# A change to a kernel

A Trainium2 kernel in Tile for eight cores. Each change is traced through the code before it is run; then its result is given, and at the end why.

## The inputs

From the reference program:

~~~python
kernel_name = 'mk_seq_postln_d1_jaxref_r8_00c926'
~~~

The reference program's inputs, by name, type and shape, before any split over the cores:

~~~text
L0_attn_src: bfloat16 [4, 1024, 128]
L0_attn_ln1_g: bfloat16 [128]
L0_attn_ln1_b: bfloat16 [128]
L0_attn_ln2_g: bfloat16 [128]
L0_attn_ln2_b: bfloat16 [128]
L0_attn_W1: bfloat16 [128, 512]
L0_attn_b1: bfloat16 [512]
L0_attn_W2: bfloat16 [512, 128]
L0_attn_b2: bfloat16 [128]
L0_ffn_w_q: bfloat16 [128, 2048]
L0_ffn_bn_gamma: bfloat16 [2048]
L0_ffn_bn_beta: bfloat16 [2048]
L0_ffn_keys: bfloat16 [8, 32, 2, 128]
L0_ffn_down_embed: bfloat16 [1024, 128]
L0_ffn_up_embed: bfloat16 [1024, 128]
~~~

## The kernel

This version passes the check below.

~~~python
import numpy as np
import ml_dtypes
import concourse.bass as bass
import concourse.tile as tile
from concourse import mybir
ACT = mybir.ActivationFunctionType
ALU = mybir.AluOpType
AX = mybir.AxisListType
F32 = mybir.dt.float32
BF16 = mybir.dt.bfloat16
I32 = mybir.dt.int32
NEG = -1.0e9
BIG = 3.0e38
THRESH_BITS = int(np.float32(300.0).view(np.int32))
ET = mybir.EngineType
EPS = 1e-5
def input_shard_spec():
    return {"L0_attn_src": (("core_a", "core_b"), None, None)}
def _table():
    p = np.arange(128)
    q64, k = np.arange(64), np.arange(128)
    band2 = np.where((k[:, None] >= q64[None]) & (k[:, None] <= q64[None] + 64), BIG, 0.0)
    q32, k96 = np.arange(32), np.arange(96)
    band1 = np.where((k96[None] >= q32[:, None]) & (k96[None] <= q32[:, None] + 64), 0.0, NEG)
    tabs = []
    for half in range(2):
        cols = {}
        cols["hm"] = ((p[:, None] // 8) % 4 == np.arange(4)[None]).astype(np.float32)
        cols["i32"] = (p[:, None] % 32 == q32[None]).astype(np.float32)
        cols["neg"] = -np.ones((128, 128))
        m0, m7 = band2.copy(), band2.copy()
        n0, n15 = band1.copy(), band1.copy()
        if half == 0:
            m0[:32] = 0
            n0[:, :32] = NEG
        else:
            m7[96:] = 0
            n15[:, 64:] = NEG
        cols["mkT"] = np.concatenate(
            [np.tile(np.where(x.T[32 * c2:32 * c2 + 32] > 0, 0.0, NEG), (4, 1)) for x in (m0, band2, m7) for c2 in range(2)], 1)
        cols["blk"] = (p[:, None] // 8 == p[None] // 8).astype(np.float32)
        cols["ones"] = np.ones((128, 128))
        cols["iota"] = np.broadcast_to(np.arange(32)[None], (128, 32))
        cols["i64"] = (p[:, None] % 64 == q64[None]).astype(np.float32)
        cols["ab"] = np.repeat(p[:, None] // 64 == np.arange(2)[None], 128, 1).astype(np.float32)
        cols["mk2"] = np.concatenate([m0, band2, band2, band2, band2, m7], 1)
        cols["mk1"] = np.concatenate([np.tile(x, (4, 1)) for x in (n0, band1, n15)], 1)
        off, o, parts = {}, 0, []
        for n, v in cols.items():
            off[n] = (o, o + v.shape[1])
            o += v.shape[1]
            parts.append(v)
        tabs.append(np.concatenate(parts, 1))
    return np.concatenate(tabs, 0).astype(ml_dtypes.bfloat16), off
def bc(ap, axis, n):
    ap = ap.unsqueeze(axis)
    shp = list(ap.shape)
    shp[axis] = n
    return ap.broadcast_to(shp)
def kernel(tc, ins, outs):
    nc = tc.nc
    groups = [list(range(8))]
    out = outs[0]
    src = ins["L0_attn_src"][0, :, :]
    tab, coff = _table()
    tab_d = nc.inline_tensor(tab, name="cst_tab")
    id_d = nc.inline_tensor(np.eye(128).astype(ml_dtypes.bfloat16), name="cst_id")
    iota_d = nc.inline_tensor(np.broadcast_to(np.arange(32, dtype=np.int32)[None], (128, 32)).copy(), name="cst_iota")
    idf_d = nc.inline_tensor(np.eye(128, dtype=np.float32), name="cst_idf")
    from contextlib import ExitStack
    es = ExitStack()
    with es:
        sb = es.enter_context(tc.tile_pool(name="sb", bufs=1))
        wk = es.enter_context(tc.tile_pool(name="wk", bufs=2))
        pa = es.enter_context(tc.tile_pool(name="pa", bufs=7, space=bass.MemoryType.PSUM))
        pf = pa
        pp = es.enter_context(tc.tile_pool(name="pp", bufs=1, space=bass.MemoryType.PSUM))
        def bank(pool, name, dt=F32):
            return pool.tile([128, 512 if dt == F32 else 1024], dt, name=name, tag="t")
        pid = nc.sync.partition_id()
        half = pid % 2
        def rows(start, n):
            return src[bass.ds(start, n), :]
        vw = sb.tile([128, 8, 128], BF16, name="vw")
        ca_ = coff["mkT"][1]
        C = sb.tile([128, ca_], BF16, name="C")
        C2 = sb.tile([128, tab.shape[1] - ca_], BF16, name="C2")
        ident = sb.tile([128, 128], BF16, name="ident")
        srcn = sb.tile([128, 4, 128], BF16, name="srcn")
        nc.gpsimd.dma_start(ident[:], id_d[:])
        nc.gpsimd.dma_start(vw[0:32, 0, :], src[480:512, :])
        nc.gpsimd.dma_start(vw[96:128, 7, :], src[512:544, :])
        nc.sync.dma_start(vw[:, 2:8:2, :], rows(half * 512 + 96, 384).rearrange("(w p) d -> p w d", p=128))
        nc.sync.dma_start(vw[32:128, 0, :], rows(half * 512, 96))
        nc.sync.dma_start(vw[0:96, 7, :], rows(half * 512 + 416, 96))
        nc.sync.dma_start(C[:], tab_d[bass.ds(half * 128, 128), 0:ca_])
        nc.sync.dma_start(vw[:, 1:7:2, :], rows(half * 512 + 32, 384).rearrange("(w p) d -> p w d", p=128))
        nc.sync.dma_start(srcn[:], rows(half * 512, 512).rearrange("(a p) d -> p a d", p=128))
        nc.scalar.preload_act_table_set("natural_log_exp_and_others")
        par = sb.tile([38, 128], BF16, name="par")
        for n, o, k in (("attn_b1", 0, 4), ("ffn_bn_gamma", 4, 16), ("ffn_bn_beta", 20, 16), ("attn_ln1_g", 36, 1), ("attn_ln1_b", 37, 1)):
            nc.gpsimd.dma_start(par[o:o + k, :], ins["L0_" + n][:].rearrange("(a p) -> a p", p=128))
        w1 = sb.tile([128, 512], BF16, name="w1")
        nc.sync.dma_start(w1[:], ins["L0_attn_W1"][:, :])
        w2 = sb.tile([128, 4, 128], BF16, name="w2")
        nc.sync.dma_start(w2[:], ins["L0_attn_W2"][:, :].rearrange("(a p) d -> p a d", p=128))
        lnp = sb.tile([128, 5, 128], BF16, name="lnp")
        for i, n in enumerate(["ln1_g", "ln1_b", "ln2_g", "ln2_b", "b2"]):
            nc.gpsimd.dma_start(lnp[:, i, :], ins["L0_attn_" + n][:].partition_broadcast(128))
        nc.sync.dma_start(C2[:], tab_d[bass.ds(half * 128, 128), ca_:])
        wq = sb.tile([128, 2048], BF16, name="wq")
        nc.sync.dma_start(wq[:], ins["L0_ffn_w_q"][:, :])
        kyl = sb.tile([128, 2, 2, 128], BF16, name="kyl")
        nc.sync.dma_start(kyl[:], ins["L0_ffn_keys"][:, :, :, :].rearrange("(b h) k p d -> (h k) b p d", b=2))
        dnl = sb.tile([128, 8, 128], BF16, name="dnl")
        nc.sync.dma_start(dnl[:], ins["L0_ffn_down_embed"][:, :].rearrange("(a p) d -> p a d", p=128))
        upr = sb.tile([128, 32, 128], BF16, name="upr")
        for q in range(4):
            nc.sync.dma_start(upr[32 * q:32 * q + 32], ins["L0_ffn_up_embed"][:, :].rearrange("(i j) d -> i j d", j=32))
        ioi = sb.tile([128, 32], I32, name="ioi")
        nc.gpsimd.dma_start(ioi[:], iota_d[:])
        idf = sb.tile([128, 128], F32, name="idf")
        nc.gpsimd.dma_start(idf[:], idf_d[:])
        eps = sb.tile([128, 1], F32, name="eps")
        nc.vector.memset(eps[:], EPS)
        def c(n):
            lo, hi = coff[n]
            return C[:, lo:hi] if hi <= ca_ else C2[:, lo - ca_:hi - ca_]
        xt = sb.tile([128, 576], BF16, name="xt")
        xm = sb.tile([128, 4, 576], BF16, name="xm")
        tp = bank(pa, "tp", BF16)
        for i in range(4):
            nc.tensor.transpose(tp[:, 128 * i:128 * i + 128], vw[:, 2 * i, :], ident[:])
        nc.tensor.transpose(tp[:, 512:640], vw[:, 7, :], ident[:])
        xm2 = sb.tile([128, 4, 512], BF16, name="xm2")
        for lo, hi in ((0, 320), (320, 576)):
            if lo == 0:
                nc.vector.tensor_copy(xt[:, 0:320], tp[:, 0:320])
            else:
                nc.scalar.copy(xt[:, 320:512], tp[:, 320:512])
                nc.scalar.copy(xt[:, 512:576], tp[:, 576:640])
            for m in range(4):
                nc.vector.tensor_scalar(xm[:, m, lo:hi], xt[:, lo:hi], c("hm")[:, m:m + 1], None, ALU.mult)
            ql, qh = max(lo, 32), min(hi, 544)
            nc.vector.tensor_tensor(xm2[:, :, ql - 32:qh - 32], xm[:, :, ql:qh], xm[:, :, ql:qh], ALU.mult)
        v1 = sb.tile([128, 8, 16, 9], BF16, name="v1")
        nc.gpsimd.memset(v1[:, :, :, 8:9], 1.0)
        nc.gpsimd.tensor_copy(v1[:, :, :, 0:8], vw[:].rearrange("p w (h d) -> p w h d", d=8))
        mk1 = c("mk1").rearrange("p (v k) -> p v k", v=3)
        mk2 = c("mk2").rearrange("p (v f) -> p v f", v=3)
        pvt = {}
        Pt = {}
        nmt = {}
        mkT = c("mkT").rearrange("p (v c k) -> p v c k", v=3, c=2)
        def scores(units):
            bk = {u: bank(pa, "s2") for u in units}
            def mm(u, o, lhsT, rhs, start, stop):
                nc.tensor.matmul(o, lhsT=lhsT, rhs=rhs, start=start, stop=stop, tile_position=(32 * u[1], 0))
            for u in units:
                pr, g = u
                r = slice(32 * g, 32 * g + 32)
                mm(u, bk[u][:], c("neg")[r, :], xm2[r, :, 128 * pr:128 * pr + 128], True, False)
            for c2 in range(2):
                for u in units:
                    pr, g = u
                    r = slice(32 * g, 32 * g + 32)
                    o = bk[u][:].rearrange("p (m a c q) -> p (m a) c q", m=4, a=2, c=2)[:, :, c2]
                    if pr in (1, 2):
                        mm(u, o, mkT[r, 1, c2, :], bc(c("i32")[r, :], 1, 8), False, False)
                    else:
                        o = bk[u][:].rearrange("p (m a c q) -> p a c m q", m=4, a=2, c=2)
                        for ab in range(2):
                            v = 0 if (pr, ab) == (0, 0) else (2 if (pr, ab) == (3, 1) else 1)
                            mm(u, o[:, ab, c2], mkT[r, v, c2, :], bc(c("i32")[r, :], 1, 4), False, False)
            for ab in range(2):
                for u in units:
                    pr, g = u
                    r = slice(32 * g, 32 * g + 32)
                    i = 2 * pr + ab
                    o = bk[u][:].rearrange("p (m a q) -> p a m q", m=4, a=2)[:, ab]
                    mm(u, o, xt[r, 64 * i:64 * i + 128], xm[r, :, 64 * i + 32:64 * i + 96], False, ab == 1)
            for u in units:
                pr, g = u
                if pr not in Pt:
                    Pt[pr] = wk.tile([128, 16, 128], BF16, name="P", tag="P")
                nc.scalar.activation(Pt[pr][:, 4 * g:4 * g + 4, :].rearrange("p m f -> p (m f)"), bk[u][:], ACT.Exp)
        def pvmm(pr, P):
            if pr // 2 not in pvt:
                pvt[pr // 2] = bank(pp, "pv")
            pv = pvt[pr // 2][:, 0:288].rearrange("p (a h e) -> p a h e", a=2, h=16)
            for h in range(16):
                for ab in range(2):
                    nc.tensor.matmul(
                        pv[64 * ab:64 * ab + 64, pr % 2, h, :], lhsT=P[:, h, 64 * ab:64 * ab + 64], rhs=v1[:, 2 * pr + ab, h, :],
                        start=True, stop=True)
        def pass1(pr):
            nm = wk.tile([128, 16], BF16, name="nm", tag="nm")
            r2 = wk.tile([128, 16, 64], BF16, name="r2", tag="r2", bufs=3)
            for g in range(4):
                r = slice(32 * g, 32 * g + 32)
                s1 = bank(pa, "s1")
                for cc in range(4):
                    t = 4 * pr + cc
                    v = 0 if t == 0 else (2 if t == 15 else 1)
                    nc.tensor.matmul(
                        s1[32 * cc:32 * cc + 32, 0:384], lhsT=c("i32")[r, :], rhs=bc(mk1[r, v, :], 1, 4),
                        start=True, stop=False, tile_position=(32 * g, 32 * cc))
                for cc in range(4):
                    t = 4 * pr + cc
                    nc.tensor.matmul(
                        s1[32 * cc:32 * cc + 32, 0:384], lhsT=xt[r, 32 * t + 32:32 * t + 64], rhs=xm[r, :, 32 * t:32 * t + 96],
                        start=False, stop=True, tile_position=(32 * g, 32 * cc))
                nc.vector.tensor_reduce(
                    nm[:, 4 * g:4 * g + 4], s1[:, 0:384].rearrange("p (m k) -> p m k", m=4), AX.X, ALU.max, negate=True)
                if g % 2:
                    hs = slice(4 * g - 4, 4 * g + 4)
                    nc.gpsimd.tensor_tensor(r2[:, hs, :], bc(nm[:, hs], 2, 64), bc(c("i64"), 1, 8), ALU.mult)
            nmt[pr] = r2
        def pass2(pr):
            r2 = nmt[pr]
            v = 0 if pr == 0 else (2 if pr == 3 else 1)
            P = wk.tile([128, 16, 128], BF16, name="P", tag="P")
            for gg in range(2):
                s2 = [bank(pa, "s2") for _ in range(2)]
                for ab in range(2):
                    i = 2 * pr + ab
                    for g_ in range(2):
                        g = 2 * gg + g_
                        r = slice(32 * g, 32 * g + 32)
                        o = s2[g_][:].rearrange("p (m a q) -> p a m q", m=4, a=2)[:, ab]
                        nc.tensor.matmul(o, lhsT=xt[r, 64 * i:64 * i + 128], rhs=xm[r, :, 64 * i + 32:64 * i + 96],
                                         start=True, stop=False, tile_position=(32 * g, 0))
                    for g_ in range(2):
                        g = 2 * gg + g_
                        o = s2[g_][:].rearrange("p (m a q) -> p a m q", m=4, a=2)[:, ab]
                        nc.tensor.matmul(o, lhsT=c("ab")[:, 128 * ab:128 * ab + 128], rhs=r2[:, 4 * g:4 * g + 4, :],
                                         start=False, stop=True)
                for g_ in range(2):
                    g = 2 * gg + g_
                    nc.scalar.activation(P[:, 4 * g:4 * g + 4, :].rearrange("p m f -> p (m f)"), s2[g_][:], ACT.Exp)
                hs = slice(8 * gg, 8 * gg + 8)
                nc.vector.tensor_tensor(P[:, hs, :], P[:, hs, :], bc(mk2[:, v, :], 1, 8), ALU.min)
            pvmm(pr, P)
        parT = sb.tile([128, 38], F32, name="parT")
        parTb = sb.tile([128, 38], BF16, name="parTb")
        w1s = sb.tile([128, 512], BF16, name="w1s")
        b1p = sb.tile([128, 4], F32, name="b1p")
        lb1b2 = sb.tile([128, 128], F32, name="lb1b2")
        srcb = sb.tile([128, 4, 128], F32, name="srcb")
        def params():
            tpp = bank(pf, "tpp", BF16)
            nc.tensor.transpose(tpp[:, 0:38], par[:], ident[0:38, 0:38])
            nc.scalar.copy(parT[:], tpp[:, 0:38])
            nc.vector.tensor_copy(parTb[:], tpp[:, 0:38])
            nc.vector.tensor_scalar(w1s[:], w1[:], parT[:, 36:37], None, ALU.mult)
            bp1 = bank(pf, "bp1")
            for b in range(4):
                nc.tensor.matmul(bp1[:, b:b + 1], lhsT=w1[:, 128 * b:128 * b + 128], rhs=parTb[:, 37:38], start=True, stop=True)
            nc.vector.tensor_tensor(b1p[:], bp1[:, 0:4], parT[:, 0:4], ALU.add)
            nc.gpsimd.tensor_tensor(lb1b2[:], lnp[:, 1, :], lnp[:, 4, :], ALU.add)
            nc.gpsimd.tensor_tensor(srcb[:], srcn[:], bc(lnp[:, 3, :], 1, 4), ALU.add)
        def ln_stats(views, np_=128):
            n = len(views)
            st = wk.tile([128, 4, 6], F32, name="st", tag="st", bufs=4)
            mv = wk.tile([128, 4, 2], F32, name="mv", tag="mv", bufs=4)
            rs = wk.tile([128, 4], F32, name="rs", tag="rs", bufs=4)
            for i, z in enumerate(views):
                nc.vector.bn_stats(st[0:np_, i, :], z)
            for i in range(n):
                nc.vector.bn_aggr(mv[0:np_, i, :], st[0:np_, i, :])
            nc.scalar.activation(rs[0:np_, 0:n], mv[0:np_, 0:n, 1], ACT.Ln, bias=eps[0:np_, :])
            nc.scalar.activation(rs[0:np_, 0:n], rs[0:np_, 0:n], ACT.Exp, scale=-0.5)
            return mv, rs
        xb = sb.tile([128, 4, 129], BF16, name="xb")
        nc.gpsimd.memset(xb[:, :, 128:129], 1.0)
        xT = sb.tile([128, 512], BF16, name="xT")
        def ffn_steps(hf):
            pv = pvt[hf][:, 0:288].rearrange("p (g e) -> p g e", e=9)
            rec = wk.tile([128, 32], F32, name="rec", tag="rec")
            nc.vector.reciprocal(rec[:], pv[:, :, 8])
            at = wk.tile([128, 32, 8], F32, name="at", tag="at")
            nc.vector.tensor_tensor(at[:], pv[:, :, 0:8], bc(rec[:], 2, 8), ALU.mult)
            rr = wk.tile([128, 2, 128], F32, name="rr", tag="rr")
            nc.vector.tensor_tensor(
                rr[:].rearrange("p a d -> p (a d)"), at[:].rearrange("p h d -> p (h d)"),
                srcn[:, 2 * hf:2 * hf + 2, :].rearrange("p a d -> p (a d)"), ALU.add)
            mv, rs = ln_stats([rr[:, k, :] for k in range(2)])
            nb = wk.tile([128, 2, 128], BF16, name="nb", tag="nb")
            for k in range(2):
                nc.vector.tensor_scalar(nb[:, k, :], rr[:, k, :], mv[:, k, 0:1], rs[:, k:k + 1], ALU.subtract, ALU.mult)
            yield
            tx = bank(pf, "tx", BF16)
            for k in range(2):
                nc.tensor.transpose(tx[:, 128 * k:128 * k + 128], nb[:, k, :], ident[:])
            x1T = wk.tile([128, 256], BF16, name="x1T", tag="x1T")
            nc.scalar.copy(x1T[:], tx[:, 0:256])
            yield
            hT = wk.tile([128, 4, 256], BF16, name="hT", tag="hT")
            for b2 in range(2):
                hp = bank(pf, "hp")
                for b_ in range(2):
                    b = 2 * b2 + b_
                    nc.tensor.matmul(hp[:, 256 * b_:256 * b_ + 256], lhsT=w1s[:, 128 * b:128 * b + 128], rhs=x1T[:], start=True, stop=True)
                for b_ in range(2):
                    b = 2 * b2 + b_
                    nc.scalar.activation(hT[:, b, :], hp[:, 256 * b_:256 * b_ + 256], ACT.Relu, bias=b1p[:, b:b + 1])
            nf = wk.tile([128, 2, 128], F32, name="nf", tag="nf")
            x1r = wk.tile([128, 2, 128], F32, name="x1r", tag="x1r")
            for k in range(2):
                nc.vector.scalar_tensor_tensor(nf[:, k, :], rr[:, k, :], mv[:, k, 0:1], lnp[:, 0, :], ALU.subtract, ALU.mult)
                nc.vector.scalar_tensor_tensor(x1r[:, k, :], nf[:, k, :], rs[:, k:k + 1], lb1b2[:], ALU.mult, ALU.add)
            yield
            fp = bank(pf, "fp")
            for k in range(2):
                for b in range(4):
                    nc.tensor.matmul(fp[:, 128 * k:128 * k + 128], lhsT=hT[:, b, 128 * k:128 * k + 128], rhs=w2[:, b, :], start=(b == 0), stop=(b == 3))
            yy = wk.tile([128, 2, 128], F32, name="yy", tag="yy")
            nc.vector.tensor_tensor(yy[:].rearrange("p a d -> p (a d)"), fp[:, 0:256], x1r[:].rearrange("p a d -> p (a d)"), ALU.add)
            mv, rs = ln_stats([yy[:, k, :] for k in range(2)])
            yield
            n2 = wk.tile([128, 2, 128], F32, name="n2", tag="n2")
            zz = wk.tile([128, 2, 128], F32, name="zz", tag="zz")
            for k in range(2):
                nc.vector.scalar_tensor_tensor(n2[:, k, :], yy[:, k, :], mv[:, k, 0:1], lnp[:, 2, :], ALU.subtract, ALU.mult)
            for k in range(2):
                nc.vector.scalar_tensor_tensor(zz[:, k, :], n2[:, k, :], rs[:, k:k + 1], srcb[:, 2 * hf + k, :], ALU.mult, ALU.add)
            mv, rs = ln_stats([zz[:, k, :] for k in range(2)])
            yield
            tx2 = bank(pf, "tx2", BF16)
            for k in range(2):
                nc.vector.tensor_scalar(xb[:, 2 * hf + k, 0:128], zz[:, k, :], mv[:, k, 0:1], rs[:, k:k + 1], ALU.subtract, ALU.mult)
                nc.tensor.transpose(tx2[:, 128 * k:128 * k + 128], xb[:, 2 * hf + k, 0:128], ident[:])
            nc.scalar.copy(xT[:, 256 * hf:256 * hf + 256], tx2[:, 0:256])
        fl = sb.tile([128, 4], F32, name="fl")
        flr = sb.tile([1, 1], F32, name="flr")
        def flag():
            xsq = sb.tile([128, 576], BF16, name="xsq")
            nc.scalar.activation(xsq[:], xt[:], ACT.Square)
            for k, (lo, hi) in enumerate(((0, 512), (512, 576))):
                nb_ = bank(pa, "nrm")
                nc.tensor.matmul(nb_[:, 0:hi - lo], lhsT=c("blk"), rhs=xsq[:, lo:hi], start=True, stop=True)
                nc.vector.tensor_reduce(fl[:, k:k + 1], nb_[:, 0:hi - lo], AX.X, ALU.max)
            nc.vector.tensor_tensor(fl[:, 2:3], fl[:, 0:1], fl[:, 1:2], ALU.max)
            ft = bank(pa, "ft")
            nc.tensor.transpose(ft[0:1, 0:128], fl[:, 2:3], idf[:])
            nc.vector.tensor_reduce(flr[:], ft[0:1, 0:128], AX.X, ALU.max)
        def ffn(hf):
            for _ in ffn_steps(hf):
                pass
        us = [(pr, g) for pr in range(4) for g in range(4)]
        for n in range(0, 16, 3):
            scores(us[n:n + 3])
            for pr in range(4):
                if n < 4 * pr + 4 <= n + 3:
                    pvmm(pr, Pt[pr])
        params()
        f0, f1 = ffn_steps(0), ffn_steps(1)
        for f in (f0, f0, f0, f1, f0, f1, f0, f1, f0, f1, f1, f1):
            next(f, None)
        flag()
        tc.mark_branch_hint_location("fb", "LikelyTaken", engines=[ET.PE, ET.Activation, ET.DVE, ET.Pool])
        big = nc.values_load(flr[:].bitcast(I32), engines=[ET.PE, ET.Activation, ET.DVE, ET.Pool],
                             skip_runtime_bounds_check_because="only compared with a constant, never an address")
        with tc.If(big > THRESH_BITS, label="fb"):
            pvt.clear()
            for hf in range(2):
                pass1(2 * hf)
                pass1(2 * hf + 1)
                pass2(2 * hf)
                pass2(2 * hf + 1)
                ffn(hf)
        cp = bank(pf, "cp")
        for T in range(4):
            nc.tensor.matmul(cp[:, 0:129], lhsT=xb[:, T, 0:128], rhs=xb[:, T, :], start=(T == 0), stop=(T == 3))
        cb = sb.tile([128, 128], BF16, name="cb")
        mx = sb.tile([128, 1], BF16, name="mx")
        nc.scalar.mul(cb[:], cp[:, 0:128], 1.0 / 4096)
        nc.vector.tensor_scalar(mx[:], cp[:, 128:129], 1.0 / 4096, None, ALU.mult)
        zw = sb.tile([128, 2048], BF16, name="zw")
        sp = bank(pp, "sp")
        for n in range(4):
            yp = bank(pa, "yp")
            o = 512 * n
            nc.tensor.matmul(yp[:], lhsT=cb[:], rhs=wq[:, o:o + 512], start=True, stop=True)
            nc.vector.tensor_tensor(zw[:, o:o + 512], yp[:], wq[:, o:o + 512], ALU.mult)
        for ph in range(16):
            nc.tensor.matmul(sp[:, 16 + ph:17 + ph], lhsT=wq[:, 128 * ph:128 * ph + 128], rhs=mx[:], start=True, stop=True)
        for ph in range(16):
            nc.tensor.matmul(sp[:, ph:ph + 1], lhsT=zw[:, 128 * ph:128 * ph + 128], rhs=c("ones")[:, 0:1], start=True, stop=True)
        stn = sb.tile([128, 32], F32, name="stn")
        nc.vector.tensor_copy(stn[:], sp[:, 0:32])
        stp = bank(pf, "stp")
        nc.tensor.transpose(stp[0:32, 0:128], stn[:], idf[:])
        stl = sb.tile([32, 128], F32, name="stl")
        nc.vector.tensor_copy(stl[:], stp[0:32, 0:128])
        sta = sb.tile([32, 8, 128], F32, name="sta")
        with tc.collective(replica_groups=groups, shared_outs=[sta[:]], sems=1) as cc:
            (recv,) = cc.sems
            inc = cc.remote_dma_broadcast_einops(sta[:], stl[:], remote_sem=recv, repeat="R p f -> S p R f")
            cc.wait_inc(recv, inc, acquire=[sta[:]])
        wqT = sb.tile([128, 16, 128], BF16, name="wqT")
        for n in range(2):
            tw = bank(pa, "tw", BF16)
            for k in range(8):
                ph = 8 * n + k
                nc.tensor.transpose(tw[:, 128 * k:128 * k + 128], wq[:, 128 * ph:128 * ph + 128], ident[:])
            nc.scalar.copy(wqT[:, 8 * n:8 * n + 8, :].rearrange("p a b -> p (a b)"), tw[:])
        kT = sb.tile([128, 2, 8, 32], BF16, name="kT")
        tk = bank(pa, "tk", BF16)
        for b in range(2):
            for p in range(2):
                o = 256 * p + 128 * b
                nc.tensor.transpose(tk[:, o:o + 128], kyl[:, b, p, :], ident[:])
        nc.vector.tensor_copy(kT[:].rearrange("p a h k -> p (a h k)"), tk[:, 0:512])
        dT = sb.tile([128, 32, 32], BF16, name="dT")
        td = bank(pa, "td", BF16)
        for a in range(8):
            nc.tensor.transpose(td[:, 128 * a:128 * a + 128], dnl[:, a, :], ident[:])
        nc.vector.tensor_copy(dT[:].rearrange("p j i -> p i j"), td[:].rearrange("p (i j) -> p i j", j=32))
        spt = bank(pp, "spt")
        for r in range(8):
            nc.tensor.matmul(spt[:, 0:32], lhsT=sta[:, r, :], rhs=idf[0:32, 0:32], start=(r == 0), stop=(r == 7))
        va = sb.tile([128, 16], F32, name="va")
        bst = sb.tile([128, 32], F32, name="bst")
        nc.vector.tensor_copy(bst[:], spt[:, 0:32])
        nc.vector.tensor_tensor(va[:], bst[:, 16:32], bst[:, 16:32], ALU.mult)
        nc.vector.tensor_tensor(va[:], bst[:, 0:16], va[:], ALU.subtract)
        nc.vector.tensor_scalar(va[:], va[:], 0.0, None, ALU.max)
        nc.scalar.activation(va[:], va[:], ACT.Ln, bias=eps[:])
        va_exp = nc.scalar.activation(va[:], va[:], ACT.Exp, scale=-0.5)
        aa = sb.tile([128, 16], F32, name="aa")
        nc.vector.tensor_tensor(aa[:], va[:], parT[:, 4:20], ALU.mult)
        kTf = kT[:].rearrange("p a h k -> p (a h) k")
        ksc = sb.tile([128, 16, 32], BF16, name="ksc")
        nc.vector.tensor_tensor(ksc[:], kTf, bc(aa[:], 2, 32), ALU.mult)
        ca = sb.tile([128, 16], F32, name="ca")
        nc.vector.tensor_tensor(ca[:], bst[:, 16:32], aa[:], ALU.mult)
        chl = sb.tile([128, 16, 2], BF16, name="chl")
        nc.vector.tensor_tensor(ca[:], parT[:, 20:36], ca[:], ALU.subtract)
        nc.vector.tensor_copy(chl[:, :, 0], ca[:])
        nc.vector.tensor_tensor(chl[:, :, 1], ca[:], chl[:, :, 0], ALU.subtract)
        mp = bank(pf, "mp")
        bp = bank(pf, "bp")
        for ph in range(16):
            nc.tensor.matmul(mp[:, 32 * ph:32 * ph + 32], lhsT=wqT[:, ph, :], rhs=ksc[:, ph, :], start=True, stop=True)
        for ph in range(16):
            nc.tensor.matmul(bp[0:2, 32 * ph:32 * ph + 32], lhsT=chl[:, ph, :], rhs=kTf[:, ph, :], start=True, stop=True)
        M = sb.tile([128, 512], BF16, name="M")
        m_ins = nc.scalar.copy(M[:], mp[:])
        bsb = sb.tile([2, 512], BF16, name="bsb")
        nc.vector.tensor_copy(bsb[:], bp[0:2, :])
        xTq = xT[:].rearrange("d (m q) -> d q m", q=4)
        hg = sb.tile([128, 32, 128], BF16, name="hg")
        def hidden():
            for jb in range(8):
                hps = bank(pa, "hps")
                for j_ in range(4):
                    j = 4 * jb + j_
                    for q in range(4):
                        nc.tensor.matmul(
                            hps[32 * q:32 * q + 32, 128 * j_:128 * j_ + 128], lhsT=dT[:, j, :], rhs=xTq[:, q, :],
                            start=True, stop=True, tile_position=(0, 32 * q))
                nc.scalar.activation(hg[:, 4 * jb:4 * jb + 4, :].rearrange("p a b -> p (a b)"), hps[:], ACT.Gelu_apprx_tanh)
            nc.scalar.preload_act_table_set("natural_log_exp_and_others")
        Aw = sb.tile([128, 32, 128], BF16, name="Aw")
        io4 = bc(c("iota").rearrange("p (a b) -> p a b", b=2), 1, 64)
        ov = out[:, :, :].rearrange("b s d -> (b s) d").rearrange("(r m q) d -> m r (q d)", r=8, q=4)
        def route(pr):
            srt = wk.tile([128, 2, 2, 8, 8], F32, name="srt", tag="srt")
            for t_ in range(2):
                T = 2 * pr + t_
                sm = bank(pf, "sm")
                nc.tensor.matmul(sm[:], lhsT=xT[:, 128 * T:128 * T + 128], rhs=M[:], start=True, stop=False)
                nc.tensor.matmul(sm[:], lhsT=c("ones")[0:2, :], rhs=bsb[:], start=False, stop=True)
                pk = wk.tile([128, 16, 32], F32, name="pk", tag="pk")
                nc.vector.scalar_tensor_tensor(
                    pk[:].bitcast(I32), sm[:].bitcast(I32).rearrange("p (a k) -> p a k", k=32), -32, bc(ioi[:], 1, 16),
                    ALU.bitwise_and, ALU.bitwise_or)
                for ph in range(16):
                    nc.vector.max(srt[:, ph // 8, t_, ph % 8, :], pk[:, ph, :])
            sx = srt[:, 0].rearrange("p t h r -> p (t h) r")
            sy = srt[:, 1].rearrange("p t h r -> p (t h) r")
            ix = wk.tile([128, 16, 8], I32, name="ix", tag="ix")
            jy = wk.tile([128, 16, 8], I32, name="jy", tag="jy")
            nc.vector.tensor_scalar(ix[:], sx.bitcast(I32), 31, 5, ALU.bitwise_and, ALU.logical_shift_left)
            nc.vector.tensor_scalar(jy[:], sy.bitcast(I32), 31, None, ALU.bitwise_and)
            cand = wk.tile([128, 16, 28], F32, name="cand", tag="cand")
            cidx = wk.tile([128, 16, 28], I32, name="cidx", tag="cidx")
            for (a0, a1, nb_, o0) in ((0, 2, 8, 0), (2, 8, 2, 16)):
                na = a1 - a0
                o1 = o0 + na * nb_
                nc.vector.tensor_tensor(
                    cand[:, :, o0:o1].rearrange("p h (a b) -> p h a b", b=nb_),
                    bc(sx[:, :, a0:a1], 3, nb_), bc(sy[:, :, 0:nb_], 2, na), ALU.add)
                nc.gpsimd.tensor_tensor(
                    cidx[:, :, o0:o1].rearrange("p h (a b) -> p h a b", b=nb_),
                    bc(ix[:, :, a0:a1], 3, nb_), bc(jy[:, :, 0:nb_], 2, na), ALU.add)
            ck = wk.tile([128, 16, 28], F32, name="ck", tag="ck")
            nc.vector.scalar_tensor_tensor(
                ck[:].bitcast(I32), cand[:].bitcast(I32), -1024, cidx[:], ALU.bitwise_and, ALU.bitwise_or)
            sel = wk.tile([128, 16, 8], F32, name="sel", tag="sel")
            for h in range(16):
                nc.vector.max(sel[:, h, :], ck[:, h, :])
            dl = wk.tile([128, 16, 8], F32, name="dl", tag="dl")
            nc.vector.tensor_tensor(dl[:], sel[:], bc(sel[:, :, 0], 2, 8), ALU.subtract)
            nc.scalar.activation(dl[:], dl[:], ACT.Exp)
            zs = wk.tile([128, 16], F32, name="zs", tag="zs")
            nc.vector.tensor_reduce(zs[:], dl[:], AX.X, ALU.add)
            nc.vector.reciprocal(zs[:], zs[:])
            tr = wk.tile([128, 3, 128], BF16, name="tr", tag="tr")
            nc.vector.tensor_tensor(tr[:, 2, :].rearrange("p (a b) -> p a b", b=8), dl[:], bc(zs[:], 2, 8), ALU.mult)
            ij = wk.tile([128, 2, 128], I32, name="ij", tag="ij")
            sfl = sel[:].rearrange("p a b -> p (a b)").bitcast(I32)
            nc.vector.tensor_scalar(ij[:, 0, :], sfl, 5, 31, ALU.logical_shift_right, ALU.bitwise_and)
            nc.vector.tensor_scalar(ij[:, 1, :], sfl, 31, None, ALU.bitwise_and)
            nc.gpsimd.tensor_copy(tr[:, 0:2, :], ij[:])
            tt = bank(pf, "tt", BF16)
            for k in range(3):
                nc.tensor.transpose(tt[:, 128 * k:128 * k + 128], tr[:, k, :], ident[:])
            ijw = wk.tile([128, 3, 128, 2], BF16, name="ijw", tag="ijw")
            nc.scalar.copy(ijw[:].rearrange("p k t u -> p (k t) u"), bc(tt[:, 0:384], 2, 2))
            return ijw
        def experts(pr, ijw):
            OI = wk.tile([128, 128, 32], BF16, name="OI", tag="OI")
            OJ = wk.tile([128, 128, 32], BF16, name="OJ", tag="OJ")
            OI4 = OI[:].rearrange("p t (a b) -> p t a b", b=2)
            OJ4 = OJ[:].rearrange("p t (a b) -> p t a b", b=2)
            for th in range(2):
                ts = slice(64 * th, 64 * th + 64)
                def pair(k):
                    return bc(ijw[:, k, ts], 2, 16)
                nc.vector.tensor_tensor(OJ4[:, ts], pair(1), io4, ALU.is_equal)
                (nc.vector if th else nc.gpsimd).tensor_tensor(OJ4[:, ts], OJ4[:, ts], pair(2), ALU.mult)
                nc.vector.tensor_tensor(OI4[:, ts], pair(0), io4, ALU.is_equal)
            for t_ in (0, 1):
                T = 2 * pr + t_
                r = slice(64 * t_, 64 * t_ + 64)
                for sh in (1, 0):
                    gp = bank(pa, "gp")
                    for s_ in range(16):
                        s = 16 * sh + s_
                        for q in range(4):
                            nc.tensor.matmul(
                                gp[32 * q:32 * q + 32, 32 * s_:32 * s_ + 32], lhsT=OI[r, 4 * s + q, :], rhs=OJ[r, 4 * s + q, :],
                                start=True, stop=True, tile_position=(64 * t_, 32 * q))
                    gs = wk.tile([128, 32, 16], BF16, name="gs", tag="gs", bufs=3)
                    nc.scalar.copy(gs[:], gp[:].rearrange("p (s j) -> p j s", j=32))
                    ms = slice(32 * T + 16 * sh, 32 * T + 16 * sh + 16)
                    nc.vector.tensor_tensor(Aw[:, :, ms], gs[:], hg[:, :, ms], ALU.mult)
        def finish(pr):
            ms = slice(64 * pr, 64 * pr + 64)
            op = [bank(pf, "op") for _ in range(4)]
            for q in range(4):
                nc.tensor.matmul(op[q][0:64, 0:128], lhsT=xTq[:, q, ms], rhs=ident[:], start=True, stop=False)
            for j in range(32):
                for q in range(4):
                    r = slice(32 * q, 32 * q + 32)
                    nc.tensor.matmul(
                        op[q][0:64, 0:128], lhsT=Aw[r, j, ms], rhs=upr[r, j, :], start=False, stop=(j == 31),
                        tile_position=(32 * q, 0))
            ob = wk.tile([64, 4, 128], BF16, name="ob", tag="ob")
            mv, rs = ln_stats([op[q][0:64, 0:128] for q in range(4)], 64)
            for q in range(4):
                nc.vector.tensor_scalar(ob[:, q, :], op[q][0:64, 0:128], mv[0:64, q, 0:1], rs[0:64, q:q + 1], ALU.subtract, ALU.mult)
            oall = wk.tile([64, 8, 512], BF16, name="oall", tag="oall")
            with tc.collective(replica_groups=groups, shared_outs=[oall[:]], sems=1) as cc:
                (recv,) = cc.sems
                inc = cc.remote_dma_broadcast_einops(
                    oall[:], ob[:].rearrange("p q d -> p (q d)"), remote_sem=recv, repeat="R p f -> S p R f")
                cc.wait_inc(recv, inc, acquire=[oall[:]])
            for i in range(2):
                nc.sync.dma_start(ov[ms, 4 * i:4 * i + 4], oall[:, 4 * i:4 * i + 4, :])
        with tc.issue_after(m_ins.ins):
            hidden()
            ijw0 = route(0)
            experts(0, ijw0)
            ijw1 = route(1)
            finish(0)
            experts(1, ijw1)
            finish(1)
~~~

## The check

Each version is built for the chip and then run in the instruction-level simulator with its race detector on. The run must end, and the outputs must be finite and agree with the reference within bounds. A version can fail by a data race, a semaphore race, a deadlock, NaN or inf, wrong values, a read of memory that it has not written, or a refusal by the build. The simulator fills memory that was never written with NaN and refuses most reads of bytes that still belong to an earlier tile. Tile gives a tile its slot at its first write; tiles of one tag take their slots in the order in which the code first writes them, while other ready work may be reordered; a deadlock over slots is found when the kernel is built.

## Change 1, to the kernel above

~~~diff
--- before.py
+++ after.py
@@ -274,6 +274,7 @@
         xb = sb.tile([128, 4, 129], BF16, name="xb")
         nc.gpsimd.memset(xb[:, :, 128:129], 1.0)
         xT = sb.tile([128, 512], BF16, name="xT")
+        yyt = [sb.tile([128, 2, 128], F32, name="yy%d" % k) for k in range(2)]
         def ffn_steps(hf):
             pv = pvt[hf][:, 0:288].rearrange("p (g e) -> p g e", e=9)
             rec = wk.tile([128, 32], F32, name="rec", tag="rec")
@@ -314,10 +315,10 @@
             for k in range(2):
                 for b in range(4):
                     nc.tensor.matmul(fp[:, 128 * k:128 * k + 128], lhsT=hT[:, b, 128 * k:128 * k + 128], rhs=w2[:, b, :], start=(b == 0), stop=(b == 3))
-            yy = wk.tile([128, 2, 128], F32, name="yy", tag="yy")
+            yy = yyt[hf]
             nc.vector.tensor_tensor(yy[:].rearrange("p a d -> p (a d)"), fp[:, 0:256], x1r[:].rearrange("p a d -> p (a d)"), ALU.add)
+            yield
             mv, rs = ln_stats([yy[:, k, :] for k in range(2)])
-            yield
             n2 = wk.tile([128, 2, 128], F32, name="n2", tag="n2")
             zz = wk.tile([128, 2, 128], F32, name="zz", tag="zz")
             for k in range(2):
@@ -354,21 +355,47 @@
                 if n < 4 * pr + 4 <= n + 3:
                     pvmm(pr, Pt[pr])
         params()
+        flag()
         f0, f1 = ffn_steps(0), ffn_steps(1)
-        for f in (f0, f0, f0, f1, f0, f1, f0, f1, f0, f1, f1, f1):
+        for f in (f0, f0, f0, f1, f0, f1, f0, f1, f0):
             next(f, None)
-        flag()
-        tc.mark_branch_hint_location("fb", "LikelyTaken", engines=[ET.PE, ET.Activation, ET.DVE, ET.Pool])
+        wqT = sb.tile([128, 16, 128], BF16, name="wqT")
+        for n in range(2):
+            tw = bank(pa, "tw", BF16)
+            for k in range(8):
+                ph = 8 * n + k
+                nc.tensor.transpose(tw[:, 128 * k:128 * k + 128], wq[:, 128 * ph:128 * ph + 128], ident[:])
+            nc.scalar.copy(wqT[:, 8 * n:8 * n + 8, :].rearrange("p a b -> p (a b)"), tw[:])
+        kT = sb.tile([128, 2, 8, 32], BF16, name="kT")
+        tk = bank(pa, "tk", BF16)
+        for b in range(2):
+            for p in range(2):
+                o = 256 * p + 128 * b
+                nc.tensor.transpose(tk[:, o:o + 128], kyl[:, b, p, :], ident[:])
+        nc.scalar.copy(kT[:].rearrange("p a h k -> p (a h k)"), tk[:, 0:512])
+        dT = sb.tile([128, 32, 32], BF16, name="dT")
+        td = bank(pa, "td", BF16)
+        for a in range(8):
+            nc.tensor.transpose(td[:, 128 * a:128 * a + 128], dnl[:, a, :], ident[:])
+        nc.scalar.copy(dT[:].rearrange("p j i -> p i j"), td[:].rearrange("p (i j) -> p i j", j=32))
+        tc.no_sync_barrier()
         big = nc.values_load(flr[:].bitcast(I32), engines=[ET.PE, ET.Activation, ET.DVE, ET.Pool],
                              skip_runtime_bounds_check_because="only compared with a constant, never an address")
-        with tc.If(big > THRESH_BITS, label="fb"):
+        next(f0, None)
+        next(f1, None)
+        with tc.If(big > THRESH_BITS):
             pvt.clear()
             for hf in range(2):
                 pass1(2 * hf)
                 pass1(2 * hf + 1)
                 pass2(2 * hf)
                 pass2(2 * hf + 1)
-                ffn(hf)
+            ffn(0)
+            f1s = ffn_steps(1)
+            for _ in range(4):
+                next(f1s)
+        next(f1, None)
+        next(f1, None)
         cp = bank(pf, "cp")
         for T in range(4):
             nc.tensor.matmul(cp[:, 0:129], lhsT=xb[:, T, 0:128], rhs=xb[:, T, :], start=(T == 0), stop=(T == 3))
@@ -398,25 +425,6 @@
             (recv,) = cc.sems
             inc = cc.remote_dma_broadcast_einops(sta[:], stl[:], remote_sem=recv, repeat="R p f -> S p R f")
             cc.wait_inc(recv, inc, acquire=[sta[:]])
-        wqT = sb.tile([128, 16, 128], BF16, name="wqT")
-        for n in range(2):
-            tw = bank(pa, "tw", BF16)
-            for k in range(8):
-                ph = 8 * n + k
-                nc.tensor.transpose(tw[:, 128 * k:128 * k + 128], wq[:, 128 * ph:128 * ph + 128], ident[:])
-            nc.scalar.copy(wqT[:, 8 * n:8 * n + 8, :].rearrange("p a b -> p (a b)"), tw[:])
-        kT = sb.tile([128, 2, 8, 32], BF16, name="kT")
-        tk = bank(pa, "tk", BF16)
-        for b in range(2):
-            for p in range(2):
-                o = 256 * p + 128 * b
-                nc.tensor.transpose(tk[:, o:o + 128], kyl[:, b, p, :], ident[:])
-        nc.vector.tensor_copy(kT[:].rearrange("p a h k -> p (a h k)"), tk[:, 0:512])
-        dT = sb.tile([128, 32, 32], BF16, name="dT")
-        td = bank(pa, "td", BF16)
-        for a in range(8):
-            nc.tensor.transpose(td[:, 128 * a:128 * a + 128], dnl[:, a, :], ident[:])
-        nc.vector.tensor_copy(dT[:].rearrange("p j i -> p i j"), td[:].rearrange("p (i j) -> p i j", j=32))
         spt = bank(pp, "spt")
         for r in range(8):
             nc.tensor.matmul(spt[:, 0:32], lhsT=sta[:, r, :], rhs=idf[0:32, 0:32], start=(r == 0), stop=(r == 7))
@@ -434,11 +442,11 @@
         ksc = sb.tile([128, 16, 32], BF16, name="ksc")
         nc.vector.tensor_tensor(ksc[:], kTf, bc(aa[:], 2, 32), ALU.mult)
         ca = sb.tile([128, 16], F32, name="ca")
-        nc.vector.tensor_tensor(ca[:], bst[:, 16:32], aa[:], ALU.mult)
+        nc.gpsimd.tensor_tensor(ca[:], bst[:, 16:32], aa[:], ALU.mult)
         chl = sb.tile([128, 16, 2], BF16, name="chl")
-        nc.vector.tensor_tensor(ca[:], parT[:, 20:36], ca[:], ALU.subtract)
-        nc.vector.tensor_copy(chl[:, :, 0], ca[:])
-        nc.vector.tensor_tensor(chl[:, :, 1], ca[:], chl[:, :, 0], ALU.subtract)
+        nc.gpsimd.tensor_tensor(ca[:], parT[:, 20:36], ca[:], ALU.subtract)
+        nc.gpsimd.tensor_copy(chl[:, :, 0], ca[:])
+        nc.gpsimd.tensor_tensor(chl[:, :, 1], ca[:], chl[:, :, 0], ALU.subtract)
         mp = bank(pf, "mp")
         bp = bank(pf, "bp")
         for ph in range(16):
@@ -460,18 +468,24 @@
                         nc.tensor.matmul(
                             hps[32 * q:32 * q + 32, 128 * j_:128 * j_ + 128], lhsT=dT[:, j, :], rhs=xTq[:, q, :],
                             start=True, stop=True, tile_position=(0, 32 * q))
-                nc.scalar.activation(hg[:, 4 * jb:4 * jb + 4, :].rearrange("p a b -> p (a b)"), hps[:], ACT.Gelu_apprx_tanh)
-            nc.scalar.preload_act_table_set("natural_log_exp_and_others")
+                last = nc.scalar.activation(hg[:, 4 * jb:4 * jb + 4, :].rearrange("p a b -> p (a b)"), hps[:], ACT.Gelu_apprx_tanh)
+            with tc.issue_after(last.ins):
+                nc.scalar.preload_act_table_set("natural_log_exp_and_others")
         Aw = sb.tile([128, 32, 128], BF16, name="Aw")
         io4 = bc(c("iota").rearrange("p (a b) -> p a b", b=2), 1, 64)
         ov = out[:, :, :].rearrange("b s d -> (b s) d").rearrange("(r m q) d -> m r (q d)", r=8, q=4)
+        def sims():
+            for T in range(4):
+                sm = bank(pf, "sm")
+                nc.tensor.matmul(sm[:], lhsT=xT[:, 128 * T:128 * T + 128], rhs=M[:], start=True, stop=False)
+                nc.tensor.matmul(sm[:], lhsT=c("ones")[0:2, :], rhs=bsb[:], start=False, stop=True)
+                smt.append(sm)
+        smt = []
         def route(pr):
             srt = wk.tile([128, 2, 2, 8, 8], F32, name="srt", tag="srt")
             for t_ in range(2):
                 T = 2 * pr + t_
-                sm = bank(pf, "sm")
-                nc.tensor.matmul(sm[:], lhsT=xT[:, 128 * T:128 * T + 128], rhs=M[:], start=True, stop=False)
-                nc.tensor.matmul(sm[:], lhsT=c("ones")[0:2, :], rhs=bsb[:], start=False, stop=True)
+                sm = smt[T]
                 pk = wk.tile([128, 16, 32], F32, name="pk", tag="pk")
                 nc.vector.scalar_tensor_tensor(
                     pk[:].bitcast(I32), sm[:].bitcast(I32).rearrange("p (a k) -> p a k", k=32), -32, bc(ioi[:], 1, 16),
@@ -525,17 +539,19 @@
             OJ = wk.tile([128, 128, 32], BF16, name="OJ", tag="OJ")
             OI4 = OI[:].rearrange("p t (a b) -> p t a b", b=2)
             OJ4 = OJ[:].rearrange("p t (a b) -> p t a b", b=2)
-            for th in range(2):
-                ts = slice(64 * th, 64 * th + 64)
-                def pair(k):
-                    return bc(ijw[:, k, ts], 2, 16)
-                nc.vector.tensor_tensor(OJ4[:, ts], pair(1), io4, ALU.is_equal)
-                (nc.vector if th else nc.gpsimd).tensor_tensor(OJ4[:, ts], OJ4[:, ts], pair(2), ALU.mult)
-                nc.vector.tensor_tensor(OI4[:, ts], pair(0), io4, ALU.is_equal)
-            for t_ in (0, 1):
-                T = 2 * pr + t_
-                r = slice(64 * t_, 64 * t_ + 64)
-                for sh in (1, 0):
+            def pair(k, ts):
+                return bc(ijw[:, k, ts], 2, 16)
+            lo, hi = slice(0, 64), slice(64, 128)
+            nc.vector.tensor_tensor(OJ4[:, lo], pair(1, lo), io4, ALU.is_equal)
+            nc.gpsimd.tensor_tensor(OJ4[:, lo], OJ4[:, lo], pair(2, lo), ALU.mult)
+            nc.vector.tensor_tensor(OJ4[:, hi], pair(1, hi), io4, ALU.is_equal)
+            nc.vector.tensor_tensor(OJ4[:, hi], OJ4[:, hi], pair(2, hi), ALU.mult)
+            nc.vector.tensor_tensor(OI4[:, hi], pair(0, hi), io4, ALU.is_equal)
+            nc.vector.tensor_tensor(OI4[:, lo], pair(0, lo), io4, ALU.is_equal)
+            for sh in (1, 0):
+                for t_ in (0, 1):
+                    T = 2 * pr + t_
+                    r = slice(64 * t_, 64 * t_ + 64)
                     gp = bank(pa, "gp")
                     for s_ in range(16):
                         s = 16 * sh + s_
@@ -571,6 +587,7 @@
             for i in range(2):
                 nc.sync.dma_start(ov[ms, 4 * i:4 * i + 4], oall[:, 4 * i:4 * i + 4, :])
         with tc.issue_after(m_ins.ins):
+            sims()
             hidden()
             ijw0 = route(0)
             experts(0, ijw0)
~~~

### Trace

1. Hunks in order.
- `yyt`: two bufs=1 tiles of [128,2,128] F32. `yy` becomes `yyt[hf]`, and one `yield` moves ahead of `ln_stats`.
- `flag()` moves before the generators, and the step list is cut to nine.
- `wqT`, `kT`, `dT` move ahead of the branch, the last two now copied by ScalarE. `tc.no_sync_barrier()` is added; the hint and label go.
- The `tc.If` body runs all four passes, then `ffn(0)`, then four steps of a fresh `ffn_steps(1)`. Two `next(f1, None)` follow it.
- `ca` and `chl` go to `nc.gpsimd`.
- The table preload sits under `tc.issue_after(last.ins)`.
- `sims()` writes four `sm` banks up front.
- `experts` reorders its one-hot builds and swaps the `sh` and `t_` loops.

2. Generator counts. The segments are S1 (`rec` to `nb`), S2 (`tx`, `x1T`), S3 (`hT`, `nf`, `x1r`), S4 (`fp`, `yy`), S5 (stats, `n2`, `zz`, stats), S6 (`xb`, `tx2`, `xT`). The tuple holds f0 at positions 1, 2, 3, 5, 7, 9, which is six, and f1 at 4, 6, 8, which is three. So f0 ends completely and f1 ends after S3. The next `next(f0, None)` returns None; `next(f1, None)` runs S4. After the branch, two calls run S5 and S6. All twelve segments run once, with every `xb` and `xT` column written before `cp`.

3. Does f1 resume with the right data when the branch is taken? S5 reads `yy`, bound to `yyt[1]`, and otherwise `lnp`, `srcb`, `eps` and fresh tiles. `mv` and `rs` are rebound by `ln_stats` after the moved yield. The branch's `f1s` takes four `next` calls, so it ends with S4's write of that same `yyt[1]`. `ffn(0)` in the branch rewrites `yyt[0]`, `xb[:, 0:2]` and the first 256 columns of `xT`. Either path leaves the correct `yyt[1]`; no stale local such as `rr` or `x1r` is needed after the branch.

4. Can the two `yyt` tiles collide? They carry explicit names `yy0` and `yy1`, the way the other `sb` tiles carry theirs. If the tag followed the list's variable alone, the bufs=1 slot would be contested; the distinct names make separate slots the natural reading. Space: 2 x 1024 bytes are added per partition, and the `wk` tag `yy` with two slots of 1024 goes. The net is zero.

5. The single slot of `pp`, in the main path. `pvmm(2)` first writes `pvt[1]` and needs `pvt[0]` released, whose readers are `reciprocal` and the multiply in f0's S1, later in the code. `flag()` now lies between. Its VectorE reduces need PE work on `pa` banks and no `pp` bank, and S1 needs no `pa` bank. S1 depends on `pvmm(0)`, `pvmm(1)` and `srcn`, so it is ready work that may be scheduled first.

6. The same slot inside the branch. Formerly `ffn(0)` preceded `pass2(2)`. Now `pass2(2)` calls `pvmm`, which needs the new `pvt[0]` released, while its readers stand in `ffn(0)` after `pass2(3)`. Is there a cycle? In strict code order there would be: `pass2(3)`'s VectorE `min` would wait on PE work behind `pvmm(2)`, and `pvmm(2)` on VectorE work behind that `min`. But ready work may be reordered; first writes within one tag keep order.

7. Tag by tag for that case. In `pa`, all s1 and s2 tiles of `pass1(2)` to `pass2(3)` are released by `tensor_reduce` or Exp, neither needing `pv`. In tag P (two slots), P2 takes P0's slot and P3 takes P1's, free after `pvmm(0)` and `pvmm(1)`; no fifth P exists. `r2` has three slots and at most two are live. `rec`, `at`, `rr` and `nb` have earlier tiles fully read before the branch. So S1 of `ffn(0)` can issue as soon as `pvmm(1)` is done, releasing the slot for `pvmm(2)`. This is the pattern of step 5, and the dependency graph is acyclic. The branch is a unit only against outside instructions.

8. What crosses the branch? `hT`, `x1r` and `rr` of f1 have their last reads in S3 or S4, before it. `pvt[1]` of the main path was read in f1's S1. `sp` comes after, when the branch's own `pv` tiles have been read within it. `big` is loaded from `flr`, written by `flag()`.

9. Moved transposes. `wq`, `kyl`, `dnl` and `ident` are DMA-loaded earlier. `tw` and `td` hold 1024 BF16, which is 2048 bytes, one bank. ScalarE reads PSUM legally, BF16 included, and writes SBUF. The `dT` output view is a permuted 3-D pattern. All three are written unconditionally before their uses.

10. GpSimd hunk: `bst`, `aa`, `parT`, `ca`, `chl`, all SBUF. The Trainium skill's GPSIMD page warns that consecutive Pool instructions do not order different Q7 cores; here each core reads only its own partitions, and Tile tracks the dependencies besides. The first copy rounds to BF16 and the second stores the residue, as before.

11. `sims()` against seven `pa` banks. `mp` and `bp` are released by the copies to `M` and `bsb`, which the sims need anyway. Four `sm` stay live and three banks rotate for the eight `hps`, each freed by Gelu. `route(0)` frees sm 0 and 1. Then `tt`, four `gp` (each freed by its `gs` copy), and `tt` again. sm 2 and 3 are freed by `route(1)`'s `pk` reads, which need only `sm`, `ioi` and `wk` slots. `finish(0)`'s four `op` come after in tag order: four plus three `gp` fits seven. No circular need appears.

12. Data under the names: `smt[T]` for T = 2*pr+t_ is 0..3, appended in that order. `smt` is bound before the call. Each `sm` accumulates start then stop on its own bank.

13. `experts`. sh=1 reads tokens 4s+q from 64 to 127, and these `hi` halves of OJ and OI are built first; sh=0 reads `lo`, whose multiply runs on GpSimd. The four (t_, sh) pairs still cover `ms` = 32T+16sh, so `Aw` is complete. Row tiles 0 and 64 now alternate, and the PSUM page forbids different row tiles in one bank at once; each `gp` is its own tile, and a reused bank waits for the `gs` copy. `pair(k, ts)` gives [128,64,16,2], matching `io4`.

14. The preload under `issue_after(last.ins)` adds a ScalarE edge from the last traced Gelu, forward in code; `last` is set in all eight trips. It cannot form a cycle.

15. Weighing: no value, memory or legality fault emerged. The riskiest new access is the branch's `pvmm(2)` write to the single `pp` slot, closed by `nc.vector.reciprocal(rec[:], pv[:, :, 8])` and the `at` multiply being ready without it. The forecast is a pass, with a slot deadlock at build as the residual risk.

Verdict before the run: it passes the check (chance of passing: 77 in 100).

### Result

The version passed the check.

## Why change 1 passed

A near version deadlocked:

~~~text
concourse.bass_interp.DeadlockException: Deadlock detected!
Tile yy_192 (needed by I-657, InstTensorTensor from kernel.py::319) is waiting for a slot of tag 'yy' (without tag= or offset=, a tile's tag is its name) of pool 'sb' (bufs=1); all of that tag's slots are held by yy_191.
If the tiles on a line above must be live at the same time, raise bufs= for their tag or give some of them another tag.
Core 0, ins I-658, BassTileConditionalBlock from kernel.py::386 deadlocked waiting for instruction I-657, InstTensorTensor from kernel.py::319 to complete in instruction I-658
[cut]
~~~

From that version to this one:

~~~diff
--- before.py
+++ after.py
@@ -275,5 +275,5 @@
         nc.gpsimd.memset(xb[:, :, 128:129], 1.0)
         xT = sb.tile([128, 512], BF16, name="xT")
-        yyt = [sb.tile([128, 2, 128], F32, name="yy") for _ in range(2)]
+        yyt = [sb.tile([128, 2, 128], F32, name="yy%d" % k) for k in range(2)]
         def ffn_steps(hf):
             pv = pvt[hf][:, 0:288].rearrange("p (g e) -> p g e", e=9)
~~~

The easiest place to break is the pair in `yyt`, both live across the branch. `ffn_steps(0)` writes and reads `yyt[0]` before it, and `ffn(0)` does so again inside it. `yyt[1]` is written by the `next(f1, None)` before the branch, may be rewritten by `f1s` inside it, and is read by `ln_stats` after it. Neither tile can be finished before the other is first written.

`name="yy%d" % k` keeps this right. The rule is in the message: "without tag= or offset=, a tile's tag is its name". `yy0` and `yy1` are two tags, each with its own slot in `sb` (bufs=1).

The near version named both `yy`. Its message says that yy_192, needed by I-657 (the `tensor_tensor` into `yy`), waits for the one slot held by yy_191, and that the conditional block I-658 waits for I-657. Likely yy_191 is `yyt[0]` and I-657 is f1's write just before the branch. The slot could be freed only after the use of `yyt[0]` inside I-658, and I-658 waits for I-657: a cycle. That version gives no program.

In the kernel before the change, `yy` was a fresh `wk` tile per call, with two slots and no use across the branch.

On a chip. No chip run of this version is shown, and a pass in the simulator leaves that open.

The trace in hindsight. The forecast was right. Step 4 decided it, with step 3 showing that both tiles are needed around the branch. Step 4 rested on a guess about tags ("the natural reading"); the message confirms it. Step 15 ranked the `pp` slot as the riskiest place; the near run failed at `yy`.

Step 13 is false in "these `hi` halves of OJ and OI are built first": the comparison into `OJ4[:, lo]` and its GpSimd multiply stand first in the code; only OI has `hi` before `lo`. Coverage of all tokens is unaffected.

The result settles the doubts of steps 6, 7 and 11: this build found no slot cycle over `pp` or `pa`.

To carry over. When a rotating tile is replaced by bufs=1 tiles made in a list and used both before and inside a `tc.If`, check that each has its own tag. Without `tag=` or `offset=` the tag is the name, so equal names share one slot.
